# A change to a kernel

A Trainium2 kernel in Tile. Each change is traced through the code before it is run; then its result is given, and at the end why.

## The inputs

The reference program's inputs, by name, type and shape:

~~~text
L0_attn_x: float32 [16, 256, 128]
L0_attn_wq: float32 [128, 128]
L0_attn_bq: float32 [128]
L0_attn_wk: float32 [128, 128]
L0_attn_bk: float32 [128]
L0_attn_wv: float32 [128, 128]
L0_attn_bv: float32 [128]
L0_attn_wo: float32 [128, 128]
L0_attn_bo: float32 [128]
L0_attn_wi1: float32 [64, 128]
L0_attn_bi1: float32 [64]
L0_attn_wi2: float32 [1, 64]
L0_attn_bi2: float32 [1]
L0_ffn_wg: float32 [128, 8]
L0_ffn_w1: float32 [8, 128, 256]
L0_ffn_w3: float32 [8, 128, 256]
L0_ffn_w2: float32 [8, 256, 128]
L1_attn_w_qkv: float32 [128, 3072]
L1_attn_w_out: float32 [1024, 128]
L1_ffn_gate_w: float32 [8, 128]
L1_ffn_w_up: float32 [8, 256, 128]
L1_ffn_w_down: float32 [8, 128, 256]
L1_ffn_expert_bias: float32 [8]
L2_attn_Wq: float32 [128, 128]
L2_attn_Wk: float32 [128, 128]
L2_attn_Wv: float32 [128, 128]
L2_attn_Wqkv: float32 [384, 128]
L2_attn_bqkv: float32 [384]
L2_attn_Wop: float32 [32, 128]
L2_attn_W2: float32 [1, 32]
L2_attn_b2: float32 [1]
L2_ffn_w1_w: float32 [512, 128]
L2_ffn_w1_s: float32 [512]
L2_ffn_w2_w: float32 [512, 128]
L2_ffn_w2_s: float32 [512]
L2_ffn_h1_w: float32 [512, 512]
L2_ffn_h1_s: float32 [512]
L2_ffn_h2_w: float32 [512, 512]
L2_ffn_h2_s: float32 [512]
L2_ffn_w3_w: float32 [128, 512]
L2_ffn_w3_s: float32 [128]
L3_attn_Wq: float32 [128, 1024]
L3_attn_Wk: float32 [128, 1024]
L3_attn_Wv: float32 [128, 1024]
L3_attn_Wo: float32 [1024, 128]
L3_attn_bo: float32 [128]
L3_ffn_kernel: float32 [128, 128]
L3_ffn_bias: float32 [128]
L3_ffn_a: float32 [128, 16]
L3_ffn_b: float32 [16, 128]
~~~

## The kernel

This version passes the check below. Parts that the changes do not touch are left out, as marked.

~~~python
import math
from contextlib import ExitStack
import concourse.bass as bass
import concourse.tile as tile
from concourse import bass_isa, mybir
from concourse.masks import make_identity
from concourse._compat import with_exitstack
F32 = mybir.dt.float32
I32 = mybir.dt.int32
AF = mybir.ActivationFunctionType
ALU = mybir.AluOpType
AX = mybir.AxisListType
PSUM = bass.MemoryType.PSUM
DRAM = bass.MemoryType.DRAM
P = 128
D = 128
T = 4096
CT = 512
NC = T // CT
TT = CT // P
S = 256
EPS = 1e-5
BIG = 1e30
def bcast(ap, axis, n):
    ap = ap.unsqueeze(axis)
    shape = list(ap.shape)
    shape[axis] = n
    return ap.to_broadcast(shape)
class Ctx:
    def __init__(self, ctx, tc):
        self.tc, self.nc = tc, tc.nc
        self.const = ctx.enter_context(tc.tile_pool(name="const", bufs=1))
        self.xp = ctx.enter_context(tc.tile_pool(name="xp", bufs=10))
        self.ps = ctx.enter_context(tc.tile_pool(name="ps", bufs=2, space=PSUM))
        self.n_evac = 0
    def sc(self):
        return self.ps.tile([P, 2, 512], F32, tag="sc", name="sc")
    def tp(self):
        return self.ps.tile([P, 512], F32, tag="tp", name="tp")
    def mm(self):
        return self.ps.tile([P, 512], F32, tag="mm", name="mm")
    def evac(self, out, in_, scale=None, share=(0, 1)):
        on = share[self.n_evac % len(share)]
        self.n_evac += 1
        if on:
            self.nc.scalar.activation(out, in_, AF.Copy, scale=1.0 if scale is None else scale)
        elif scale is None:
            self.nc.vector.tensor_copy(out, in_)
        else:
            self.nc.vector.tensor_scalar(out, in_, scale, None, ALU.mult)
    def load(self, pool, name, shape, src):
        t = pool.tile(shape, F32, name=name)
        self.nc.sync.dma_start(t, src)
        return t
    def column(self, pool, name, vec, n=P):
        k = vec.shape[0] // n
        t = pool.tile([n, k], F32, name=name)
        with self.nc.allow_non_contiguous_dma(reason="a bias vector"):
            self.nc.sync.dma_start(t, vec.rearrange("(k p) -> p k", p=n))
        return t
    def row(self, pool, name, vec):
        t = pool.tile([P, vec.shape[0]], F32, name=name)
        self.nc.sync.dma_start(t, vec.partition_broadcast(P))
        return t
    def layernorm(self, pool, x, xn):
        nc = self.nc
        st = pool.tile([P, TT, 6], F32, tag="ln_st", name="ln_st")
        mv = pool.tile([P, TT, 2], F32, tag="ln_mv", name="ln_mv")
        for t in range(TT):
            nc.vector.bn_stats(st[:, t, :], x[:, t, :])
            nc.vector.bn_aggr(mv[:, t, :], st[:, t, :])
        v = pool.tile([P, TT], F32, tag="ln_v", name="ln_v")
        nc.vector.tensor_scalar(v, mv[:, :, 1], EPS, None, ALU.add)
        yi = pool.tile([P, TT], I32, tag="ln_y", name="ln_y")
        nc.vector.tensor_scalar(yi, v.bitcast(I32), -0.5, float(0x5F3759DF), ALU.mult, ALU.add)
        y = yi.bitcast(F32)
        h = pool.tile([P, TT], F32, tag="ln_h", name="ln_h")
        for _ in range(4):
            nc.vector.scalar_tensor_tensor(h, y, -0.5, y, ALU.mult, ALU.mult)
            nc.vector.tensor_tensor(h, h, v, ALU.mult)
            nc.vector.scalar_tensor_tensor(y, h, 1.5, y, ALU.add, ALU.mult)
        for t in range(TT):
            nc.vector.tensor_scalar(
                xn[:, t, :], x[:, t, :], mv[:, t, 0:1], y[:, t : t + 1], ALU.subtract, ALU.mult
            )
    def transpose4(self, dst, src):
        pt = self.tp()
        for t in range(4):
            self.nc.tensor.transpose(pt[:, t * P : (t + 1) * P], src[:, t, :], self.ident)
        self.evac(dst, pt)
    def sigmoid(self, pool, out, in_, neg_bias=0.0):
        nc = self.nc
        e = pool.tile(list(out.shape), F32, tag="sig_e", name="sig_e")
        nc.scalar.activation(e, in_, AF.Exp, scale=-1.0, bias=neg_bias)
        nc.vector.tensor_scalar(e, e, 1.0, None, ALU.add)
        nc.vector.reciprocal(out, e)
def make_consts(k):
    nc, const = k.nc, k.const
    def full(name, shape, val):
        t = const.tile(shape, F32, name=name)
        nc.gpsimd.memset(t, val)
        return t
    def keep(t, pattern, base, mult, op, fill):
        nc.gpsimd.affine_select(
            out=t, in_=t, pattern=pattern, compare_op=op, fill=fill, base=base, channel_multiplier=mult
        )
    k.ident = const.tile([P, P], F32, name="ident")
    make_identity(nc, k.ident)
    k.causal = full("causal", [P, 384], 0.0)
    keep(k.causal[:, 0:128], [[-1, 128]], 0, 1, ALU.is_ge, 1e9)
    keep(k.causal[:, 128:384], [[-1, 256]], 128, 1, ALU.is_ge, 1e9)
    k.sparse = full("sparse", [P, 384], 0.0)
    keep(k.sparse[:, 0:128], [[-1, 128]], 0, 1, ALU.is_ge, BIG)
    keep(k.sparse[:, 128:384], [[-1, 256]], 128, 1, ALU.is_ge, BIG)
    keep(k.sparse[:, 64:128], [[1, 64]], 64 + 16, -1, ALU.is_ge, BIG)
    keep(k.sparse[:, 192:384], [[1, 192]], 64 + 16 - 128, -1, ALU.is_ge, BIG)
    k.dist = const.tile([P, 384], F32, name="dist")
    nc.gpsimd.iota(k.dist[:, 0:256], [[1, 256]], base=0, channel_multiplier=-1, allow_small_or_imprecise_dtypes=True)
    keep(k.dist[:, 0:256], [[1, 256]], 0, -1, ALU.is_ge, 1e18)
    nc.gpsimd.tensor_copy(k.dist[:, 256:384], k.dist[:, 0:128])
    k.before8 = full("before8", [P, 8, 8], 1.0)
    keep(k.before8, [[1, 8], [-1, 8]], 0, 0, ALU.is_gt, 0.0)
KEEP = 76
NH0 = 16
NE = 8
CAP = 512
HID = 256
def layer0(k, a, x_out, load_next):
    tc, nc = k.tc, k.nc
    with ExitStack() as ctx:
        w = ctx.enter_context(tc.tile_pool(name="w0", bufs=1))
        keepp = ctx.enter_context(tc.tile_pool(name="keep0", bufs=NC))
        one = ctx.enter_context(tc.tile_pool(name="one0", bufs=1))
        p2 = ctx.enter_context(tc.tile_pool(name="p0", bufs=2))
        dram = ctx.enter_context(tc.tile_pool(name="dram0", bufs=1, space=DRAM))
        xn_d = dram.tile([T, D], F32, name="xn_d")
        acc_d = dram.tile([T, D], F32, name="acc_d")
        x_in = a["L0_attn_x"].rearrange("b s d -> (b s) d")
        def full(name, shape, val):
            t = w.tile(shape, F32, name=name)
            nc.gpsimd.memset(t, val)
            return t
        ones = full("ones", [P, P], 1.0)
        ustrict = full("ustrict", [P, P], 1.0)
        nc.gpsimd.affine_select(
            out=ustrict, in_=ustrict, pattern=[[1, P]], compare_op=ALU.is_gt, fill=0.0, base=0, channel_multiplier=-1
        )
        iota = w.tile([P, P], F32, name="iota")
        nc.gpsimd.iota(iota, [[1, P]], base=0, channel_multiplier=0, allow_small_or_imprecise_dtypes=True)
        tokid = w.tile([P, 32], F32, name="tokid")
        nc.gpsimd.iota(tokid, [[P, 32]], base=0, channel_multiplier=1, allow_small_or_imprecise_dtypes=True)
        before = full("before", [P, 2, S], 1.0)
        nc.gpsimd.affine_select(
            out=before, in_=before, pattern=[[P, 2], [-1, S]], compare_op=ALU.is_gt, fill=0.0, base=0,
            channel_multiplier=1,
        )
        hm = full("hm", [P, NH0], 1.0)
        nc.gpsimd.affine_select(
            out=hm, in_=hm, pattern=[[-8, NH0]], compare_op=ALU.is_ge, fill=0.0, base=0, channel_multiplier=1
        )
        nc.gpsimd.affine_select(
            out=hm, in_=hm, pattern=[[8, NH0]], compare_op=ALU.is_ge, fill=0.0, base=7, channel_multiplier=-1
        )
        xns, xnTs = [], []
        for c in range(NC):
            x = k.xp.tile([P, TT, D], F32, tag="x", name="x")
            nc.sync.dma_start(x, x_in[c * CT : (c + 1) * CT, :].rearrange("(t p) d -> p t d", p=P))
            if c == 0:
                wg = k.load(w, "wg", [P, NE], a["L0_ffn_wg"])
            xn = keepp.tile([P, TT, D], F32, tag="xn", name="xn")
            k.layernorm(p2, x, xn)
            nc.sync.dma_start(xn_d[c * CT : (c + 1) * CT, :].rearrange("(t p) d -> p t d", p=P), xn)
            xnT = keepp.tile([P, CT], F32, tag="xnT", name="xnT")
            k.transpose4(xnT, xn)
            xns.append(xn)
            xnTs.append(xnT)
        nc.sync.dma_start(acc_d, x_in)
        wq = k.load(w, "wq", [P, D], a["L0_attn_wqT"])
        wk = k.load(w, "wk", [P, D], a["L0_attn_wkT"])
        wv = k.load(w, "wv", [P, D], a["L0_attn_wvT"])
        wo = k.load(w, "wo", [P, D], a["L0_attn_woT"])
        wi1 = k.load(w, "wi1", [P, 64], a["L0_attn_wi1T"])
        wi2 = k.load(w, "wi2", [64, 1], a["L0_attn_wi2T"])
        wi2r = w.tile([64, P], F32, name="wi2r")
# ... lines 185 to 190 left out
        bo = k.row(w, "bo", a["L0_attn_bo"])
        w1 = k.load(w, "w1", [P, NE, HID], a["L0_ffn_w1"].rearrange("e d h -> d e h"))
        w3 = k.load(w, "w3", [P, NE, HID], a["L0_ffn_w3"].rearrange("e d h -> d e h"))
        w2 = k.load(w, "w2", [P, NE, 2, D], a["L0_ffn_w2"].rearrange("e (c p) d -> p e c d", p=P))
        load_next()
        sc = one.tile([P, NE, 32], F32, name="gate")
        for c in range(NC):
# ... lines 198 to 203 left out
            m = p2.tile([P, TT], F32, tag="g_m", name="g_m")
            nc.vector.tensor_reduce(m, lg, AX.X, ALU.max)
            e = p2.tile([P, TT, NE], F32, tag="g_e", name="g_e")
# ... lines 207 to 213 left out
        thr = one.tile([P, NE], I32, name="thr")
        nc.vector.memset(thr, 0)
        thr_f = thr.bitcast(F32)
        cnt = one.tile([P, NE], F32, name="cnt")
        for bit in range(29, -1, -1):
            cand = p2.tile([P, NE], I32, tag="cand", name="cand")
            nc.vector.tensor_single_scalar(cand, thr, 1 << bit, op=ALU.bitwise_or)
            ge = p2.tile([P, NE, 32], F32, tag="ge", name="ge")
# ... lines 222 to 225 left out
            inc = p2.tile([P, NE], I32, tag="inc", name="inc")
            nc.vector.tensor_scalar(inc, pc[:, :NE], float(CAP), float(1 << bit), ALU.is_ge, ALU.mult)
            nc.vector.tensor_tensor(thr, thr, inc, ALU.bitwise_or)
        def flat(t):
            return t.rearrange("p e t -> p (e t)")
        def prefix(mask):
            pp = k.mm()
            nc.tensor.matmul(pp[:, 0:256], lhsT=ones, rhs=flat(mask), start=True, stop=True)
            nc.tensor.matmul(pp[:, 256:512], lhsT=ustrict, rhs=flat(mask), start=True, stop=True)
            tot = pp[:, 0:256].rearrange("p (e t) -> p e t", e=NE)
            cur = p2.tile([P, NE, 32], F32, tag="pre", name="pre")
            nc.vector.memset(cur[:, :, 0:1], 0.0)
            nc.vector.tensor_copy(cur[:, :, 1:32], tot[:, :, 0:31])
            for step in (1, 2, 4, 8, 16):
                nxt = p2.tile([P, NE, 32], F32, tag="pre", name="pre")
# ... lines 241 to 243 left out
            out = p2.tile([P, NE, 32], F32, tag="prefix", name="prefix")
            nc.vector.tensor_tensor(flat(out), flat(cur), pp[:, 256:512], ALU.add)
            return out
        sel = one.tile([P, NE, 32], F32, name="sel")
        eq = one.tile([P, NE, 32], F32, name="eq")
# ... lines 249 to 253 left out
        need = one.tile([P, NE], F32, name="need")
# ... lines 255 to 260 left out
        fl = one.tile([P, NE, 32], F32, name="fl")
        pm = one.tile([P, NE, 32], F32, name="pm")
        nc.vector.tensor_scalar(fl, pos, 128.0, None, ALU.is_ge)
        for lim in (256.0, 384.0):
            nc.vector.scalar_tensor_tensor(flat(fl), flat(pos), lim, flat(fl), ALU.is_ge, ALU.add)
        nc.vector.scalar_tensor_tensor(flat(pm), flat(fl), -128.0, flat(pos), ALU.mult, ALU.add)
        vals = one.tile([P, NE, 32, 4, 2], F32, name="vals")
        for q in range(4):
            oh = p2.tile([P, NE, 32], F32, tag="ge", name="ohq")
# ... lines 270 to 273 left out
        def attention(c):
            xn, xnT = xns[c], xnTs[c]
            ph = k.mm()
            nc.tensor.matmul(ph[:64, :], lhsT=wi1, rhs=xnT, start=True, stop=True)
            hT = p2.tile([64, CT], F32, tag="hT", name="hT", bufs=1)
            nc.scalar.activation(hT, ph[:64, :], AF.Relu, bias=bi1[:, 0:1])
            pi = k.mm()
            nc.tensor.matmul(pi, lhsT=wi2r, rhs=hT, start=True, stop=True)
            imp = p2.tile([P, CT], F32, tag="imp", name="imp", bufs=1)
            nc.vector.tensor_scalar(imp, pi, bi2[:, 0:1], None, ALU.add)
            pcol = k.tp()
            for t in range(TT):
                nc.tensor.transpose(pcol[:, t : t + 1], imp[0:1, t * P : (t + 1) * P], k.ident[0:1, 0:1])
            col = p2.tile([P, TT], F32, tag="col", name="col")
            nc.vector.tensor_copy(col, pcol[:, :TT])
            r1 = p2.tile([P, TT], F32, tag="r1", name="r1")
            r2 = p2.tile([P, TT], F32, tag="r2", name="r2")
            for t in range(TT):
                seq = imp[:, (t // 2) * S : (t // 2 + 1) * S]
                junk = p2.tile([P, S], F32, tag="junk", name="junk")
                nc.vector.tensor_scalar(
                    junk, seq, col[:, t : t + 1], None, ALU.is_gt, ALU.add, accum_out=r1[:, t : t + 1]
                )
                junk = p2.tile([P, S], F32, tag="junk", name="junk")
# ... lines 298 to 303 left out
            for b in range(2):
                for i in range(2):
                    t = 2 * b + i
                    pick = p2.tile([P, KEEP], F32, tag="pick", name="pick")
                    nc.vector.tensor_scalar(pick, iota[:, :KEEP], r1[:, t : t + 1], None, ALU.is_equal)
                    nc.tensor.matmul(
                        px[:, b * KEEP : (b + 1) * KEEP], lhsT=xn[:, t, :], rhs=pick, start=(i == 0), stop=(i == 1)
                    )
            xsT = p2.tile([P, 2 * KEEP], F32, tag="xsT", name="xsT")
# ... lines 313 to 315 left out
            kT = p2.tile([P, 2 * KEEP], F32, tag="kT", name="kT")
            nc.vector.tensor_scalar(kT, pk[:, : 2 * KEEP], bk[:, 0:1], None, ALU.add)
            pq = k.mm()
            nc.tensor.matmul(pq, lhsT=wq, rhs=xnT, start=True, stop=True)
            qT = p2.tile([P, CT], F32, tag="qT", name="qT", bufs=1)
            nc.scalar.activation(qT, pq, AF.Identity, bias=bq[:, 0:1])
            o = p2.tile([P, TT, D], F32, tag="o", name="o", bufs=1)
            for b in range(2):
                pv = k.mm()
                nc.tensor.matmul(
                    pv[:KEEP, :D], lhsT=xsT[:, b * KEEP : (b + 1) * KEEP], rhs=wv, start=True, stop=True
                )
                v1 = p2.tile([P, NH0, 9], F32, tag="v1", name="v1")
                nc.gpsimd.memset(v1[:KEEP, :, 8:9], 1.0)
                nc.vector.tensor_tensor(
                    v1[:KEEP, :, 0:8], pv[:KEEP, :D].rearrange("p (h d) -> p h d", h=NH0),
                    bv[:KEEP, :].rearrange("p (h d) -> p h d", h=NH0), ALU.add,
                )
                kb = p2.tile([P, NH0, KEEP], F32, tag="kb", name="kb")
                nc.gpsimd.tensor_tensor(
                    kb, bcast(kT[:, b * KEEP : (b + 1) * KEEP], 1, NH0), bcast(hm, 2, KEEP), ALU.mult
                )
                for i in range(2):
                    t = 2 * b + i
                    po = k.mm()
                    for half in range(2):
# ... lines 342 to 349 left out
                        m = p2.tile([P, 2, 4], F32, tag="a_m", name="a_m")
                        nc.vector.tensor_reduce(m, s4, AX.X, ALU.max)
                        e = p2.tile([P, 8, KEEP], F32, tag="a_e", name="a_e")
# ... lines 353 to 356 left out
                        eT = p2.tile([P, 8, P], F32, tag="a_eT", name="a_eT")
# ... lines 358 to 372 left out
                    rs = p2.tile([P, NH0], F32, tag="a_rs", name="a_rs")
# ... lines 374 to 377 left out
            oT = p2.tile([P, CT], F32, tag="oT", name="oT", bufs=1)
            k.transpose4(oT, o)
            pw = k.mm()
            for t in range(TT):
                nc.tensor.matmul(
                    pw[:, t * P : (t + 1) * P], lhsT=oT[:, t * P : (t + 1) * P], rhs=wo, start=True, stop=True
                )
            r = k.xp.tile([P, TT, D], F32, tag="x", name="x")
            nc.vector.tensor_tensor(r, pw.rearrange("p (t d) -> p t d", t=TT), bcast(bo, 1, TT), ALU.add)
            attn_out.append(r)
        def expert(e):
            pix = k.mm()
            for t in range(32):
                oh = p2.tile([P, P], F32, tag="ohp", name="ohp", bufs=4)
                nc.vector.tensor_scalar(oh, iota, pm[:, e, t : t + 1], None, ALU.is_equal)
                nc.tensor.matmul(
                    pix[:8, :P], lhsT=vals[:, e, t, :, :].rearrange("p q v -> p (q v)"), rhs=oh,
                    start=(t == 0), stop=(t == 31),
                )
            ixT = p2.tile([8, P], F32, tag="ixT", name="ixT")
# ... lines 398 to 401 left out
            ids = p2.tile([P, 4], I32, tag="ids", name="ids")
            nc.vector.tensor_copy(ids, ixv[:, :, 0])
            scr = p2.tile([P, 4], F32, tag="scr", name="scr")
            nc.vector.tensor_copy(scr, ixv[:, :, 1])
            xr = p2.tile([P, 4, D], F32, tag="xr", name="xr")
            for q in range(4):
                nc.gpsimd.indirect_dma_start(
                    out=xr[:, q, :], out_offset=None, in_=xn_d,
                    in_offset=bass.IndirectOffsetOnAxis(ap=ids[:, q : q + 1], axis=0),
                )
                nc.vector.tensor_scalar(xr[:, q, :], xr[:, q, :], scr[:, q : q + 1], None, ALU.mult)
            xrT = p2.tile([P, CAP], F32, tag="xrT", name="xrT", bufs=1)
            k.transpose4(xrT, xr)
            g = p2.tile([P, 2, CAP], F32, tag="g", name="g", bufs=1)
            for hc in range(2):
                p1 = k.sc()
                nc.tensor.matmul(p1[:, 0, :], lhsT=w1[:, e, hc * P : (hc + 1) * P], rhs=xrT, start=True, stop=True)
                nc.tensor.matmul(p1[:, 1, :], lhsT=w3[:, e, hc * P : (hc + 1) * P], rhs=xrT, start=True, stop=True)
                sl = p2.tile([P, CAP], F32, tag="sl", name="sl", bufs=1)
                nc.scalar.activation(sl, p1[:, 0, :], AF.Silu)
                nc.vector.tensor_tensor(g[:, hc, :], p1[:, 1, :], sl, ALU.mult)
            py = k.mm()
            for q in range(4):
                for hc in range(2):
                    nc.tensor.matmul(
                        py[:, q * P : (q + 1) * P], lhsT=g[:, hc, q * P : (q + 1) * P], rhs=w2[:, e, hc, :],
                        start=(hc == 0), stop=(hc == 1),
                    )
            y = p2.tile([P, 4, D], F32, tag="y", name="y")
            k.evac(y.rearrange("p q d -> p (q d)"), py)
            for q in range(4):
                nc.gpsimd.indirect_dma_start(
                    out=acc_d, out_offset=bass.IndirectOffsetOnAxis(ap=ids[:, q : q + 1], axis=0),
                    in_=y[:, q, :], in_offset=None, compute_op=ALU.add,
                )
        for c in range(NC):
            attention(c)
            expert(c)
        for c in range(NC):
            xa = p2.tile([P, TT, D], F32, tag="xa", name="xa")
            nc.sync.dma_start(xa, acc_d[c * CT : (c + 1) * CT, :].rearrange("(t p) d -> p t d", p=P))
            nc.gpsimd.tensor_tensor(attn_out[c], attn_out[c], xa, ALU.add)
            x_out.append(attn_out[c])
def attention64(k, wk_, xnT, b, wq, wkk, wv, mask):
    nc = k.nc
    seq = slice(b * S, (b + 1) * S)
    oT = wk_.tile([P, 8, S], F32, tag="oT", name="oT")
    for g in range(4):
        pq = k.mm()
        for i in range(2):
            c0 = (2 * g + i) * P
            nc.tensor.matmul(pq[:, i * S : (i + 1) * S], lhsT=wq[:, c0 : c0 + P], rhs=xnT[:, seq], start=True, stop=True)
        qT = wk_.tile([P, 2, S], F32, tag="qT", name="qT")
        k.evac(qT.rearrange("p i s -> p (i s)"), pq, scale=-0.125, share=(1, 0))
        pk = k.mm()
        for i in range(2):
            c0 = (2 * g + i) * P
            nc.tensor.matmul(pk[:, i * S : (i + 1) * S], lhsT=wkk[:, c0 : c0 + P], rhs=xnT[:, seq], start=True, stop=True)
        kT = wk_.tile([P, 2, S], F32, tag="kT", name="kT")
        k.evac(kT.rearrange("p i s -> p (i s)"), pk, share=(1, 0))
        pv = k.mm()
        for t in range(2):
            t0 = b * S + t * P
            nc.tensor.matmul(
                pv[:, t * S : (t + 1) * S], lhsT=xnT[:, t0 : t0 + P], rhs=wv[:, g * 256 : (g + 1) * 256],
                start=True, stop=True,
            )
        v = wk_.tile([P, 2, 256], F32, tag="v", name="v")
        k.evac(v.rearrange("p t d -> p (t d)"), pv, share=(1, 0))
        sums = wk_.tile([P, 2, 4], F32, tag="sums", name="sums")
        po = k.mm()
        for i in range(2):
# ... lines 474 to 480 left out
            e = wk_.tile([P, 2, 384], F32, tag="e", name="e")
            mn = wk_.tile([P, 4], F32, tag="mn", name="mn")
            for qt, c0, c1 in ((0, 0, 128), (1, 128, 384)):
                for j in range(2):
                    m1 = mn[:, 2 * qt + j : 2 * qt + j + 1]
                    nc.vector.tensor_tensor_reduce(
                        out=e[:, j, c0:c1], in0=ps[:, j, c0:c1], in1=mask[:, c0:c1], scale=1.0, scalar=3e38,
                        op0=ALU.add, op1=ALU.min, accum_out=m1,
                    )
                    nc.scalar.activation(
# ... lines 491 to 493 left out
            for j in range(2):
# ... lines 495 to 497 left out
                eT = wk_.tile([P, 3, P], F32, tag="eT", name="eT", bufs=3)
# ... lines 499 to 506 left out
        o = wk_.tile([P, 2, 256], F32, tag="o", name="o")
        nc.vector.tensor_tensor(
            o.rearrange("p t (h d) -> p (t h) d", d=64), po.rearrange("p (h d) -> p h d", d=64),
            bcast(sums.rearrange("p t h -> p (t h)"), 2, 64), ALU.mult,
        )
        pt = k.tp()
        for i in range(2):
            for t in range(2):
                nc.tensor.transpose(
                    pt[:, i * S + t * P : i * S + (t + 1) * P], o[:, t, i * P : (i + 1) * P], k.ident
                )
        k.evac(oT[:, 2 * g : 2 * g + 2, :].rearrange("p i s -> p (i s)"), pt, share=(1, 0))
    return oT
def normalized(k, wk_, x):
    xn = wk_.tile([P, TT, D], F32, tag="xn", name="xn")
    k.layernorm(wk_, x, xn)
    xnT = wk_.tile([P, CT], F32, tag="xnT", name="xnT")
    k.transpose4(xnT, xn)
    return xnT
def layer1(k, wk_, w, x):
    nc = k.nc
    xnT = normalized(k, wk_, x)
    pg = k.mm()
    for t in range(TT):
        nc.tensor.matmul(
            pg[:, t * NE : (t + 1) * NE], lhsT=xnT[:, t * P : (t + 1) * P], rhs=w["gate"], start=True, stop=True
        )
    s = wk_.tile([P, TT, NE], F32, tag="g_s", name="g_s")
    k.sigmoid(wk_, s, pg[:, : TT * NE].rearrange("p (t e) -> p t e", e=NE))
    bs = wk_.tile([P, TT, NE], F32, tag="g_bs", name="g_bs")
    nc.vector.tensor_tensor(bs, s, bcast(w["ebias"], 1, TT), ALU.add)
    other, own = bcast(bs, 2, NE), bcast(bs, 3, NE)
    r4 = wk_.tile([P, TT, NE, NE], F32, tag="g_r4", name="g_r4", bufs=1)
    q4 = wk_.tile([P, TT, NE, NE], F32, tag="g_q4", name="g_q4", bufs=1)
    nc.vector.tensor_tensor(r4, other, own, ALU.is_equal)
    nc.vector.tensor_tensor(
        r4.rearrange("p t e f -> p t (e f)"), r4.rearrange("p t e f -> p t (e f)"),
        bcast(k.before8.rearrange("p e f -> p (e f)"), 1, TT), ALU.mult,
    )
    nc.vector.tensor_tensor(q4, other, own, ALU.is_gt)
    nc.vector.tensor_tensor(r4, r4, q4, ALU.add)
    rank = wk_.tile([P, TT, NE], F32, tag="g_rk", name="g_rk")
    nc.vector.tensor_reduce(rank, r4, AX.X, ALU.add)
    w2 = wk_.tile([P, TT, NE], F32, tag="g_w2", name="g_w2")
    fr = lambda t: t.rearrange("p t e -> p (t e)")
    nc.vector.scalar_tensor_tensor(fr(w2), fr(rank), 1.5, fr(s), ALU.is_lt, ALU.mult)
    nc.vector.tensor_tensor(w2, w2, w2, ALU.mult)
    acc = k.xp.tile([P, TT, D], F32, tag="x", name="x")
    for b in range(2):
        oT = attention64(k, wk_, xnT, b, w["qkv"][:, 0:1024], w["qkv"][:, 1024:2048], w["qkv"][:, 2048:3072], k.sparse)
        po = k.mm()
        for t in range(2):
            for p in range(8):
                nc.tensor.matmul(
                    po[:, t * P : (t + 1) * P], lhsT=oT[:, p, t * P : (t + 1) * P], rhs=w["out"][:, p, :],
                    start=(p == 0), stop=(p == 7),
                )
        nc.vector.tensor_tensor(
            acc[:, 2 * b : 2 * b + 2, :], po[:, 0:256].rearrange("p (t d) -> p t d", t=2),
            x[:, 2 * b : 2 * b + 2, :], ALU.add,
        )
    for e in range(NE):
        ph = k.sc()
        for hc in range(2):
            nc.tensor.matmul(ph[:, hc, :], lhsT=w["up"][:, e, hc * P : (hc + 1) * P], rhs=xnT, start=True, stop=True)
        r = wk_.tile([P, 2, CT], F32, tag="ff", name="ff_r", bufs=5)
        if e % 2:
            nc.scalar.activation(r, ph, AF.Relu)
        else:
            nc.vector.tensor_scalar(r, ph, 0.0, None, ALU.max)
        h = wk_.tile([P, 2, CT], F32, tag="ff", name="ff_h", bufs=5)
        nc.gpsimd.tensor_tensor(h, r, r, ALU.mult)
        py = k.mm()
        for t in range(TT):
            for hc in range(2):
                nc.tensor.matmul(
                    py[:, t * P : (t + 1) * P], lhsT=h[:, hc, t * P : (t + 1) * P], rhs=w["down"][:, e, hc, :],
                    start=(hc == 0), stop=(hc == 1),
                )
        for t in range(TT):
            nc.vector.scalar_tensor_tensor(
                acc[:, t, :], py[:, t * P : (t + 1) * P], w2[:, t, e : e + 1], acc[:, t, :], ALU.mult, ALU.add
            )
    return acc
NG = 4
DH = 32
HF = 512
def layer2(k, wk_, w, x):
    nc = k.nc
    xnT = normalized(k, wk_, x)
    pq = k.mm()
    nc.tensor.matmul(pq, lhsT=w["q"], rhs=xnT, start=True, stop=True)
    qin = wk_.tile([P, CT], F32, tag="o", name="qin")
    nc.vector.tensor_copy(qin, pq)
    rq = wk_.tile([P, CT], F32, tag="rq", name="rq", bufs=1)
    nc.scalar.activation(rq, qin, AF.Relu)
    ph = k.mm()
    nc.tensor.matmul(ph[:DH, :], lhsT=w["op"], rhs=rq, start=True, stop=True)
    hT = wk_.tile([DH, CT], F32, tag="hT", name="hT", bufs=1)
    nc.vector.tensor_copy(hT, ph[:DH, :])
    pd = k.tp()
    for t in range(TT):
        nc.tensor.matmul(pd[:, t : t + 1], lhsT=hT[:, t * P : (t + 1) * P], rhs=w["w2"], start=True, stop=True)
    dx = wk_.tile([P, TT], F32, tag="dx", name="dx")
    k.sigmoid(wk_, dx, pd[:, :TT], neg_bias=w["nb2"][:, 0:1])
    nc.vector.tensor_scalar(dx, dx, float(S), None, ALU.mult)
    reach = wk_.tile([P, NG, TT], F32, tag="reach", name="reach")
    for g in range(NG):
        nc.vector.tensor_scalar(reach[:, g, :], dx, float(32 << g), None, ALU.add)
    pq = k.mm()
    nc.tensor.matmul(pq, lhsT=w["qkv"][:, 0:P], rhs=qin, start=True, stop=True)
    qT = wk_.tile([P, CT], F32, tag="qT", name="qT2")
    nc.vector.tensor_scalar(qT, pq, w["bqkv"][:, 0:1], -2.0 / math.sqrt(S), ALU.add, ALU.mult)
    pk = k.mm()
    nc.tensor.matmul(pk, lhsT=w["qkv"][:, P : 2 * P], rhs=qin, start=True, stop=True)
    kT = wk_.tile([P, CT], F32, tag="kT", name="kT2")
    nc.scalar.activation(kT, pk, AF.Identity, bias=w["bqkv"][:, 1:2])
    pv = k.mm()
    for t in range(TT):
        nc.tensor.matmul(
            pv[:, t * P : (t + 1) * P], lhsT=qin[:, t * P : (t + 1) * P], rhs=w["qkv"][:, 2 * P : 3 * P],
            start=True, stop=True,
        )
    v = wk_.tile([P, TT, D], F32, tag="v", name="v2")
    nc.vector.tensor_tensor(v, pv.rearrange("p (t d) -> p t d", t=TT), bcast(w["bv"], 1, TT), ALU.add)
    acc = k.xp.tile([P, TT, D], F32, tag="x", name="x")
    for b in range(2):
        po = k.mm()
        sums = wk_.tile([P, 2, NG], F32, tag="sums", name="sums2")
        for gp in range(2):
            ps = k.sc()
            for q0, ks, c0, c1 in ((0, 0, 0, 256), (P, P, 256, 384)):
                for j in range(2):
                    g = 2 * gp + j
                    r = slice(DH * g, DH * g + DH)
                    nc.tensor.matmul(
                        ps[:, j, c0:c1], lhsT=qT[r, b * S + q0 : b * S + q0 + P],
# ... lines 644 to 646 left out
            e = wk_.tile([P, 2, 384], F32, tag="e", name="e2")
            mk = wk_.tile([P, 2, 384], F32, tag="mk", name="mk")
            mn = wk_.tile([P, 4], F32, tag="mn", name="mn2")
            for qt, c0, c1 in ((0, 0, 256), (1, 256, 384)):
                for j in range(2):
# ... lines 652 to 657 left out
                    nc.vector.tensor_tensor_reduce(
                        out=e[:, j, c0:c1], in0=ps[:, j, c0:c1], in1=mk[:, j, c0:c1], scale=1.0, scalar=3e38,
                        op0=ALU.add, op1=ALU.min, accum_out=m1,
                    )
                    nc.scalar.activation(
# ... lines 663 to 665 left out
            for j in range(2):
# ... lines 667 to 669 left out
                    nc.tensor.transpose(pt[:, n * P : (n + 1) * P], e[:, j, n * P : (n + 1) * P], k.ident)
                eT = wk_.tile([P, 3, P], F32, tag="eT", name="eT2", bufs=3)
                k.evac(eT.rearrange("p n q -> p (n q)"), pt[:, :384])
                gs = slice(g * DH, (g + 1) * DH)
                o0 = po[:, g * DH : (g + 1) * DH]
                nc.tensor.matmul(o0, lhsT=eT[:, 0, :], rhs=v[:, 2 * b, gs], start=True, stop=False)
                nc.tensor.matmul(o0, lhsT=eT[:, 1, :], rhs=v[:, 2 * b + 1, gs], start=False, stop=True)
                nc.tensor.matmul(
                    po[:, P + g * DH : P + (g + 1) * DH], lhsT=eT[:, 2, :], rhs=v[:, 2 * b + 1, gs],
                    start=True, stop=True,
                )
        nc.vector.reciprocal(sums, sums)
        o = wk_.tile([P, 2, D], F32, tag="o2", name="o2")
        nc.vector.tensor_tensor(
            o.rearrange("p t (g d) -> p (t g) d", d=DH), po[:, :256].rearrange("p (h d) -> p h d", d=DH),
            bcast(sums.rearrange("p t g -> p (t g)"), 2, DH), ALU.mult,
        )
        nc.gpsimd.tensor_tensor(acc[:, 2 * b : 2 * b + 2, :], o, x[:, 2 * b : 2 * b + 2, :], ALU.add)
    NF = HF // P
    def hidden():
        halves = [wk_.tile([P, 2, CT], F32, tag="ff", name=f"ff_{i}", bufs=5) for i in range(2)]
        return [halves[c // 2][:, c % 2, :] for c in range(NF)]
    ha = hidden()
    for m in range(NF):
        ph = k.sc()
        nc.tensor.matmul(ph[:, 0, :], lhsT=w["f1"][:, m * P : (m + 1) * P], rhs=xnT, start=True, stop=True)
        nc.tensor.matmul(ph[:, 1, :], lhsT=w["f2"][:, m * P : (m + 1) * P], rhs=xnT, start=True, stop=True)
        sl = wk_.tile([P, CT], F32, tag="ff_s", name="ff_s")
        nc.scalar.activation(sl, ph[:, 0, :], AF.Silu, scale=w["s1"][:, m : m + 1])
        nc.vector.scalar_tensor_tensor(ha[m], ph[:, 1, :], w["s2"][:, m : m + 1], sl, ALU.mult, ALU.mult)
    src = ha
    for wh, sh in (("h1", "sh1"), ("h2", "sh2")):
        dst = hidden()
        for m2 in range(NF // 2):
            ph = k.sc()
            for i in range(2):
                m = 2 * m2 + i
                for c in range(NF):
                    nc.tensor.matmul(
                        ph[:, i, :], lhsT=w[wh][:, c, m * P : (m + 1) * P], rhs=src[c],
                        start=(c == 0), stop=(c == NF - 1),
                    )
                nc.scalar.activation(dst[m], ph[:, i, :], AF.Gelu, scale=w[sh][:, m : m + 1])
        src = dst
    py = k.mm()
    for t in range(TT):
        for c in range(NF):
            nc.tensor.matmul(
                py[:, t * P : (t + 1) * P], lhsT=src[c][:, t * P : (t + 1) * P], rhs=w["f3"][:, c, :],
                start=(c == 0), stop=(c == NF - 1),
            )
    y = wk_.tile([P, TT, D], F32, tag="y2", name="y2", bufs=1)
    nc.vector.tensor_tensor(y, py.rearrange("p (t d) -> p t d", t=TT), bcast(w["s3"], 1, TT), ALU.mult)
    nc.vector.tensor_tensor(acc, acc, y, ALU.add)
    return acc
def quantized(k, pool, a):
    nc = k.nc
    kw = k.load(pool, "kw", [P, D], a["L3_ffn_kernel"])
    la = k.load(pool, "la", [16, D], a["L3_ffn_aT"])
    lb = k.load(pool, "lb", [16, D], a["L3_ffn_b"])
    m = pool.tile([P, 1], F32, name="q_m")
    nc.vector.tensor_reduce(m, kw, AX.X, ALU.max, apply_absolute_value=True)
    mx = pool.tile([P, 1], F32, name="q_mx")
    nc.gpsimd.partition_all_reduce(mx, m, P, bass_isa.ReduceOp.max)
    scale = pool.tile([P, 1], F32, name="q_scale")
    nc.vector.tensor_scalar(scale, mx, 1.0 / 7.0, None, ALU.mult)
    inv = pool.tile([P, 1], F32, name="q_inv")
    nc.vector.reciprocal(inv, scale)
    q = pool.tile([P, D], F32, name="q_q")
    nc.vector.tensor_scalar(q, kw, inv[:, 0:1], None, ALU.mult)
    nc.vector.tensor_scalar(q, q, 12582912.0, None, ALU.add)
    nc.vector.tensor_scalar(q, q, 12582912.0, None, ALU.subtract)
    nc.vector.tensor_scalar(q, q, 7.0, -8.0, ALU.min, ALU.max)
    pab = k.mm()
    nc.tensor.matmul(pab[:, :D], lhsT=la, rhs=lb, start=True, stop=True)
    weff = pool.tile([P, D], F32, name="weff")
    nc.vector.tensor_scalar(q, q, scale[:, 0:1], None, ALU.mult)
    nc.vector.tensor_tensor(weff, pab[:, :D], q, ALU.add)
    bias = k.row(pool, "bias3", a["L3_ffn_bias"])
    bo = k.row(pool, "bo3", a["L3_attn_bo"])
    nc.vector.tensor_tensor(bias, bias, bo, ALU.add)
    return weff, bias
def layer3(k, wk_, w, x, out):
    nc = k.nc
    xnT = normalized(k, wk_, x)
    res = k.xp.tile([P, TT, D], F32, tag="x", name="res")
    for b in range(2):
        oT = attention64(k, wk_, xnT, b, w["q"], w["k"], w["v"], k.causal)
        po = k.mm()
        for t in range(2):
            t0 = b * S + t * P
            nc.tensor.matmul(po[:, t * P : (t + 1) * P], lhsT=xnT[:, t0 : t0 + P], rhs=w["eff"], start=True, stop=False)
            for p in range(8):
                nc.tensor.matmul(
                    po[:, t * P : (t + 1) * P], lhsT=oT[:, p, t * P : (t + 1) * P], rhs=w["o"][:, p, :],
                    start=False, stop=(p == 7),
                )
        half = res[:, 2 * b : 2 * b + 2, :]
        nc.vector.tensor_tensor(
            half, po[:, 0:256].rearrange("p (t d) -> p t d", t=2), bcast(w["bias"], 1, 2), ALU.add
        )
        nc.gpsimd.tensor_tensor(half, half, x[:, 2 * b : 2 * b + 2, :], ALU.add)
    nc.sync.dma_start(out.rearrange("(t p) d -> p t d", p=P), res)
@with_exitstack
def tile_kernel(ctx: ExitStack, tc: tile.TileContext, a: dict, out: bass.AP):
    k = Ctx(ctx, tc)
    make_consts(k)
    wp1 = ctx.enter_context(tc.tile_pool(name="w1", bufs=1))
    w1 = {}
    def load1():
        w1["gate"] = k.load(wp1, "gate1", [P, NE], a["L1_ffn_gate_wT"])
        w1["ebias"] = k.row(wp1, "ebias", a["L1_ffn_expert_bias"])
        w1["qkv"] = k.load(wp1, "qkv1", [P, 3072], a["L1_attn_w_qkv"])
        w1["out"] = k.load(wp1, "out1", [P, 8, D], a["L1_attn_w_out"].rearrange("(c p) d -> p c d", p=P))
        w1["up"] = k.load(wp1, "up1", [P, NE, HID], a["L1_ffn_w_upT"].rearrange("e d h -> d e h"))
        w1["down"] = k.load(wp1, "down1", [P, NE, 2, D], a["L1_ffn_w_downT"].rearrange("e (c p) d -> p e c d", p=P))
    xs = []
    layer0(k, a, xs, load1)
    wp = ctx.enter_context(tc.tile_pool(name="w23", bufs=1))
    w2 = {
        "q": k.load(wp, "q2", [P, D], a["L2_attn_WqT"]),
        "op": k.load(wp, "op2", [P, DH], a["L2_attn_WopT"]),
        "w2": k.load(wp, "w22", [DH, 1], a["L2_attn_W2T"]),
        "nb2": k.row(wp, "nb2", a["L2_attn_b2"]),
        "qkv": k.load(wp, "qkv2", [P, 3 * D], a["L2_attn_WqkvT"]),
        "bqkv": k.column(wp, "bqkv", a["L2_attn_bqkv"]),
        "bv": k.row(wp, "bv2", a["L2_attn_bqkv"][2 * D : 3 * D]),
        "f1": k.load(wp, "f1", [P, HF], a["L2_ffn_w1_wT"]),
        "s1": k.column(wp, "s1", a["L2_ffn_w1_s"]),
        "f2": k.load(wp, "f2", [P, HF], a["L2_ffn_w2_wT"]),
        "s2": k.column(wp, "s2", a["L2_ffn_w2_s"]),
        "h1": k.load(wp, "h1", [P, 4, HF], a["L2_ffn_h1_wT"].rearrange("(c p) h -> p c h", p=P)),
        "sh1": k.column(wp, "sh1", a["L2_ffn_h1_s"]),
        "h2": k.load(wp, "h2", [P, 4, HF], a["L2_ffn_h2_wT"].rearrange("(c p) h -> p c h", p=P)),
        "sh2": k.column(wp, "sh2", a["L2_ffn_h2_s"]),
        "f3": k.load(wp, "f3", [P, 4, D], a["L2_ffn_w3_wT"].rearrange("(c p) d -> p c d", p=P)),
        "s3": k.row(wp, "s3", a["L2_ffn_w3_s"]),
    }
    tc.nc.vector.tensor_scalar(w2["nb2"], w2["nb2"], -1.0, None, ALU.mult)
    w3 = {
        "q": k.load(wp, "q3", [P, 1024], a["L3_attn_Wq"]),
        "k": k.load(wp, "k3", [P, 1024], a["L3_attn_Wk"]),
        "v": k.load(wp, "v3", [P, 1024], a["L3_attn_Wv"]),
        "o": k.load(wp, "o3", [P, 8, D], a["L3_attn_Wo"].rearrange("(c p) d -> p c d", p=P)),
    }
    w3["eff"], w3["bias"] = quantized(k, wp, a)
    wk_ = ctx.enter_context(tc.tile_pool(name="work", bufs=2))
    for c in range(NC):
        xs[c] = layer1(k, wk_, w1, xs[c])
    for c in range(NC):
        xs[c] = layer2(k, wk_, w2, xs[c])
    for c in range(NC):
        layer3(k, wk_, w3, xs[c], out[c * CT : (c + 1) * CT, :])
_PLAIN = [
    "L0_attn_x", "L0_attn_bq", "L0_attn_bk", "L0_attn_bv", "L0_attn_bo", "L0_attn_bi1", "L0_attn_bi2",
    "L0_ffn_wg", "L0_ffn_w1", "L0_ffn_w3", "L0_ffn_w2", "L1_attn_w_qkv", "L1_attn_w_out", "L1_ffn_expert_bias",
    "L2_attn_bqkv", "L2_attn_b2", "L2_ffn_w1_s", "L2_ffn_w2_s", "L2_ffn_h1_s", "L2_ffn_h2_s", "L2_ffn_w3_s",
    "L3_attn_Wq", "L3_attn_Wk", "L3_attn_Wv", "L3_attn_Wo", "L3_attn_bo", "L3_ffn_kernel", "L3_ffn_bias", "L3_ffn_b",
]
_TURNED = [
    "L0_attn_wq", "L0_attn_wk", "L0_attn_wv", "L0_attn_wo", "L0_attn_wi1", "L0_attn_wi2", "L1_ffn_gate_w",
    "L1_ffn_w_up", "L1_ffn_w_down", "L2_attn_Wq", "L2_attn_Wqkv", "L2_attn_Wop", "L2_attn_W2", "L2_ffn_w1_w",
    "L2_ffn_w2_w", "L2_ffn_h1_w", "L2_ffn_h2_w", "L2_ffn_w3_w", "L3_ffn_a",
]
def kernel(**inputs):
    import numpy as _np
    import concourse.bacc as _bacc
    import concourse.tile as _tile
    from concourse import mybir as _mybir
    from concourse.bass_utils import run_bass_kernel_spmd as _run
    nc = _bacc.Bacc("TRN2", target_bir_lowering=False, num_devices=1)
    given = {name: _np.asarray(inputs[name]) for name in _PLAIN}
    given |= {f"{name}T": _np.swapaxes(_np.asarray(inputs[name]), -1, -2) for name in _TURNED}
    arrays, args = {}, {}
    for name, v in given.items():
        v = _np.ascontiguousarray(v)
        arrays[f"in_{name}"] = v
        args[name] = nc.dram_tensor(f"in_{name}", v.shape, _mybir.dt.from_np(v.dtype), kind="ExternalInput").ap()
    out = nc.dram_tensor("out_dram", (T, D), _mybir.dt.float32, kind="ExternalOutput").ap()
    with _tile.TileContext(nc) as tc:
        tile_kernel(tc, args, out)
    r = _run(nc, [arrays], core_ids=[0])
    return r.results[0]["out_dram"].reshape(16, 256, 128)
~~~

## The check

Each version is built for the chip and then run in the instruction-level simulator with its race detector on. The run must end, and the outputs must be finite and agree with the reference within bounds. A version can fail by a data race, a semaphore race, a deadlock, NaN or inf, wrong values, a read of memory that it has not written, or a refusal by the build. The simulator fills memory that was never written with NaN and refuses most reads of bytes that still belong to an earlier tile. Tile gives a tile its slot at its first write; tiles of one tag take their slots in the order in which the code first writes them, while other ready work may be reordered; a deadlock over slots is found when the kernel is built.

## Change 1, to the kernel above

~~~diff
--- before.py
+++ after.py
@@ -442,10 +442,9 @@
             nc.sync.dma_start(xa, acc_d[c * CT : (c + 1) * CT, :].rearrange("(t p) d -> p t d", p=P))
             nc.gpsimd.tensor_tensor(attn_out[c], attn_out[c], xa, ALU.add)
             x_out.append(attn_out[c])
-def attention64(k, wk_, xnT, b, wq, wkk, wv, mask):
+def attention64(k, wk_, oT, xnT, b, wq, wkk, wv, mask):
     nc = k.nc
     seq = slice(b * S, (b + 1) * S)
-    oT = wk_.tile([P, 8, S], F32, tag="oT", name="oT")
     for g in range(4):
         pq = k.mm()
         for i in range(2):
@@ -516,16 +515,23 @@
                     pt[:, i * S + t * P : i * S + (t + 1) * P], o[:, t, i * P : (i + 1) * P], k.ident
                 )
         k.evac(oT[:, 2 * g : 2 * g + 2, :].rearrange("p i s -> p (i s)"), pt, share=(1, 0))
-    return oT
+        yield 8.0
 def normalized(k, wk_, x):
     xn = wk_.tile([P, TT, D], F32, tag="xn", name="xn")
     k.layernorm(wk_, x, xn)
     xnT = wk_.tile([P, CT], F32, tag="xnT", name="xnT")
     k.transpose4(xnT, xn)
     return xnT
-def layer1(k, wk_, w, x):
+def weave(lanes):
+    lanes = [[iter(steps), total, 0.0] for steps, total in lanes if total]
+    while lanes:
+        lane = min(lanes, key=lambda v: v[2] / v[1])
+        try:
+            lane[2] += next(lane[0])
+        except StopIteration:
+            lanes.remove(lane)
+def gate1(k, wk_, w, xnT):
     nc = k.nc
-    xnT = normalized(k, wk_, x)
     pg = k.mm()
     for t in range(TT):
         nc.tensor.matmul(
@@ -551,9 +557,14 @@
     fr = lambda t: t.rearrange("p t e -> p (t e)")
     nc.vector.scalar_tensor_tensor(fr(w2), fr(rank), 1.5, fr(s), ALU.is_lt, ALU.mult)
     nc.vector.tensor_tensor(w2, w2, w2, ALU.mult)
-    acc = k.xp.tile([P, TT, D], F32, tag="x", name="x")
+    return w2
+def attention1(k, wk_, w, x, xnT, acc):
+    nc = k.nc
     for b in range(2):
-        oT = attention64(k, wk_, xnT, b, w["qkv"][:, 0:1024], w["qkv"][:, 1024:2048], w["qkv"][:, 2048:3072], k.sparse)
+        oT = wk_.tile([P, 8, S], F32, tag="oT", name="oT")
+        yield from attention64(
+            k, wk_, oT, xnT, b, w["qkv"][:, 0:1024], w["qkv"][:, 1024:2048], w["qkv"][:, 2048:3072], k.sparse
+        )
         po = k.mm()
         for t in range(2):
             for p in range(8):
@@ -565,6 +576,9 @@
             acc[:, 2 * b : 2 * b + 2, :], po[:, 0:256].rearrange("p (t d) -> p t d", t=2),
             x[:, 2 * b : 2 * b + 2, :], ALU.add,
         )
+        yield 3.0
+def moe1(k, wk_, w, w2, xnT, y):
+    nc = k.nc
     for e in range(NE):
         ph = k.sc()
         for hc in range(2):
@@ -584,14 +598,17 @@
                     start=(hc == 0), stop=(hc == 1),
                 )
         for t in range(TT):
-            nc.vector.scalar_tensor_tensor(
-                acc[:, t, :], py[:, t * P : (t + 1) * P], w2[:, t, e : e + 1], acc[:, t, :], ALU.mult, ALU.add
-            )
-    return acc
+            if e == 0:
+                nc.vector.tensor_scalar(y[:, t, :], py[:, t * P : (t + 1) * P], w2[:, t, 0:1], None, ALU.mult)
+            else:
+                nc.vector.scalar_tensor_tensor(
+                    y[:, t, :], py[:, t * P : (t + 1) * P], w2[:, t, e : e + 1], y[:, t, :], ALU.mult, ALU.add
+                )
+        yield 3.5
 NG = 4
 DH = 32
 HF = 512
-def layer2(k, wk_, w, x):
+def layer2(k, wk_, w, x, acc):
     nc = k.nc
     xnT = normalized(k, wk_, x)
     pq = k.mm()
@@ -629,7 +646,7 @@
         )
     v = wk_.tile([P, TT, D], F32, tag="v", name="v2")
     nc.vector.tensor_tensor(v, pv.rearrange("p (t d) -> p t d", t=TT), bcast(w["bv"], 1, TT), ALU.add)
-    acc = k.xp.tile([P, TT, D], F32, tag="x", name="x")
+    yield 5.0
     for b in range(2):
         po = k.mm()
         sums = wk_.tile([P, 2, NG], F32, tag="sums", name="sums2")
@@ -678,6 +695,7 @@
                     po[:, P + g * DH : P + (g + 1) * DH], lhsT=eT[:, 2, :], rhs=v[:, 2 * b + 1, gs],
                     start=True, stop=True,
                 )
+            yield 3.0
         nc.vector.reciprocal(sums, sums)
         o = wk_.tile([P, 2, D], F32, tag="o2", name="o2")
         nc.vector.tensor_tensor(
@@ -697,6 +715,7 @@
         sl = wk_.tile([P, CT], F32, tag="ff_s", name="ff_s")
         nc.scalar.activation(sl, ph[:, 0, :], AF.Silu, scale=w["s1"][:, m : m + 1])
         nc.vector.scalar_tensor_tensor(ha[m], ph[:, 1, :], w["s2"][:, m : m + 1], sl, ALU.mult, ALU.mult)
+        yield 1.7
     src = ha
     for wh, sh in (("h1", "sh1"), ("h2", "sh2")):
         dst = hidden()
@@ -710,6 +729,7 @@
                         start=(c == 0), stop=(c == NF - 1),
                     )
                 nc.scalar.activation(dst[m], ph[:, i, :], AF.Gelu, scale=w[sh][:, m : m + 1])
+                yield 3.5
         src = dst
     py = k.mm()
     for t in range(TT):
@@ -721,7 +741,7 @@
     y = wk_.tile([P, TT, D], F32, tag="y2", name="y2", bufs=1)
     nc.vector.tensor_tensor(y, py.rearrange("p (t d) -> p t d", t=TT), bcast(w["s3"], 1, TT), ALU.mult)
     nc.vector.tensor_tensor(acc, acc, y, ALU.add)
-    return acc
+    yield 3.5
 def quantized(k, pool, a):
     nc = k.nc
     kw = k.load(pool, "kw", [P, D], a["L3_ffn_kernel"])
@@ -754,7 +774,8 @@
     xnT = normalized(k, wk_, x)
     res = k.xp.tile([P, TT, D], F32, tag="x", name="res")
     for b in range(2):
-        oT = attention64(k, wk_, xnT, b, w["q"], w["k"], w["v"], k.causal)
+        oT = wk_.tile([P, 8, S], F32, tag="oT", name="oT")
+        yield from attention64(k, wk_, oT, xnT, b, w["q"], w["k"], w["v"], k.causal)
         po = k.mm()
         for t in range(2):
             t0 = b * S + t * P
@@ -769,6 +790,7 @@
             half, po[:, 0:256].rearrange("p (t d) -> p t d", t=2), bcast(w["bias"], 1, 2), ALU.add
         )
         nc.gpsimd.tensor_tensor(half, half, x[:, 2 * b : 2 * b + 2, :], ALU.add)
+        yield 3.8
     nc.sync.dma_start(out.rearrange("(t p) d -> p t d", p=P), res)
 @with_exitstack
 def tile_kernel(ctx: ExitStack, tc: tile.TileContext, a: dict, out: bass.AP):
@@ -814,12 +836,27 @@
     }
     w3["eff"], w3["bias"] = quantized(k, wp, a)
     wk_ = ctx.enter_context(tc.tile_pool(name="work", bufs=2))
-    for c in range(NC):
-        xs[c] = layer1(k, wk_, w1, xs[c])
-    for c in range(NC):
-        xs[c] = layer2(k, wk_, w2, xs[c])
-    for c in range(NC):
-        layer3(k, wk_, w3, xs[c], out[c * CT : (c + 1) * CT, :])
+    acc1, acc2, y1 = {}, {}, {}
+    def heads(c):
+        if c - 2 >= 0:
+            yield from layer3(k, wk_, w3, acc2[c - 2], out[(c - 2) * CT : (c - 1) * CT, :])
+        if c < NC:
+            yield from attention1(k, wk_, w1, xs[c], xn1[c], acc1[c])
+    def units(c):
+        if 0 <= c - 1 < NC:
+            acc2[c - 1] = k.xp.tile([P, TT, D], F32, tag="x", name="x")
+            yield from layer2(k, wk_, w2, acc1[c - 1], acc2[c - 1])
+        if c < NC:
+            y1[c] = wk_.tile([P, TT, D], F32, tag="y1", name="y1")
+            yield from moe1(k, wk_, w1, gate1(k, wk_, w1, xn1[c]), xn1[c], y1[c])
+    xn1 = {}
+    for c in range(NC + 2):
+        if c < NC:
+            xn1[c] = normalized(k, wk_, xs[c])
+            acc1[c] = k.xp.tile([P, TT, D], F32, tag="x", name="x")
+        weave([(heads(c), 70.0 * (c >= 2) + 70.0 * (c < NC)), (units(c), 52.0 * (1 <= c <= NC) + 28.0 * (c < NC))])
+        if c < NC:
+            tc.nc.gpsimd.tensor_tensor(acc1[c], acc1[c], y1[c], ALU.add)
 _PLAIN = [
     "L0_attn_x", "L0_attn_bq", "L0_attn_bk", "L0_attn_bv", "L0_attn_bo", "L0_attn_bi1", "L0_attn_bi2",
     "L0_ffn_wg", "L0_ffn_w1", "L0_ffn_w3", "L0_ffn_w2", "L1_attn_w_qkv", "L1_attn_w_out", "L1_ffn_expert_bias",
~~~

### Trace

1. The diff, in order.
 - `attention64` takes `oT` as an argument and becomes a generator (`yield 8.0` per g).
 - `weave` is new: it steps the lane with the smallest done/total ratio.
 - `layer1` splits into `gate1`, `attention1`, `moe1`. `acc` becomes two sums, `acc1` and `y1`.
 - `moe1` writes `y` at e == 0 by `tensor_scalar`, then accumulates.
 - `layer2` takes `acc` and yields after its projections, after each gp, and in the feed-forward.
 - `layer3` yields. The tag "oT" is now requested by the callers.
 - `tile_kernel` replaces three loops by one over c in 0..9: layer1 of chunk c, layer2 of c-1 and layer3 of c-2 are interleaved. New tag "y1" in `work`. All three layers share `work` (bufs=2), `xp` (10) and the PSUM tags.

2. Are the new names written before they are read? `xn1[c]` and `acc1[c]` are set before `weave`. `acc2[c-1]` is set in `units(c)` and read by `heads(c+1)`, one iteration later. `y1[c]` is fully written at e == 0, since t covers 0..3 with `w2[:, t, 0:1]`. `acc1[c]` is written over both halves by `attention1`, and the final gpsimd add has SBUF operands only. `NC + 2` = 10 trips give layer3 chunks 0..7 at c = 2..9. At c = 9 `units` has total 0 and is dropped by `if total`. Data flow in the host code is sound.

3. The new `tensor_scalar` reads PSUM `py` with a [P,1] scalar `w2[:, t, 0:1]` in SBUF and writes fp32 SBUF. VectorE may do this. The old accumulation form is unchanged. Nothing to pursue here.

4. Does `xp` (10 slots) suffice? At c = 0: eight xs plus acc1[0] is 9. At c = 1: xs[1..7] (7), acc1[0], acc2[0], acc1[1] is 10, xs[0] having been freed. At c = 2: xs[2..7] (6), acc1[1], acc2[0] is 8; then come first writes. `acc2[1]` is first written after units progress 11/80 = 0.14, `res` near heads progress 32/140 = 0.23, and `acc1[2]` in attention1 after layer3. So acc2[1] is the 9th and res the 10th. `acc1[2]` comes after `layer3` has issued its last read of acc2[0] and its output DMA, so slots come back without needing acc1[2]. The count fits for this trip.

5. Space: "y1" adds 4*128*4 = 2048 bytes per slot, 4 KiB in all. No other tag grows. Left-out lines prevent a total; the growth is small.

6. PSUM tag "mm" (2 slots) across yields. In `layer2`, `po = k.mm()` is held over the yields after gp = 0 and gp = 1. Between these, an attention64 step uses pq, pk, pv in turn and then its `po`. One slot is held by layer2's po, and the other serves pq, pk, pv and po one after another, each evacuated before the next is required. Attention64's `po` is consumed before `yield 8.0`. Some lines of layer2 are left out, but the printed calls leave one slot turning over, provided a slot is taken from those free.

7. Now the tag "xnT", bufs=2, requested by `normalized` for all three layers. Previously each layer's xnT was dead before the third successor was needed in program order. Trip c = 0: xn1[0] only. Trip c = 1: xn1[1], then layer2(0)'s xnT. xn1[0]'s readers (attention1(0), moe1(0), gate1(0)) were all issued in trip 0, so two tiles live in two slots. This trip can proceed.

8. Trip c = 2. `xn1[2] = normalized(...)` is written first and takes one slot; its readers are attention1(2), which follows layer3 in the heads lane, and gate1/moe1(2), which follow layer2 in the units lane. `weave` gets lanes with totals 140 and 80, both at 0.0. `min` returns the first, heads: layer3(0) runs `xnT = normalized(...)`, the second slot, then g = 0 of `attention64`, and yields 8.0, ratio 0.057. Units at 0.0 is next: layer2(1) runs `xnT = normalized(k, wk_, x)`, a third tile of the tag.

9. Question: can that third tile get a slot early enough? Candidates are xn1[2] and layer3(0)'s xnT. The older tiles xn1[1] and layer2(0)'s are already those whose slots were reused.
 - Layer3(0)'s xnT is still read at g = 1..3 of b = 0, at `lhsT=xnT[:, t0 : t0 + P], rhs=w["eff"]`, and throughout b = 1. All of this is written in the code after layer2's first step.
 - xn1[2] is read by attention1(2), written after layer3, and by moe1(2), written after the whole of layer2(1) in its own lane.
 So the `evac(dst, pt)` into the third xnT must wait for readers that come later in the code.

10. Question: may those later readers be moved ahead of it? Tile may reorder ready work, so a wait alone is not a cycle. Follow the "mm" tag. Right after its xnT, layer2(1) executes `pq = k.mm()` and `nc.tensor.matmul(pq, lhsT=w["q"], rhs=xnT, ...)`; that matmul is pq's first write and reads the blocked tile. In layer3's next step g = 1 begins with `pq = k.mm()`, also tag "mm", later in code order. Tiles of one tag are first written in code order, so layer3's g = 1 pq cannot be written before layer2's pq.

11. Close the chain:
 - layer2(1) xnT waits for a slot held by layer3(0)'s xnT or by xn1[2];
 - layer3(0)'s xnT is released only after its remaining reads, the next being the g = 1 matmuls into an "mm" tile;
 - that tile waits for layer2(1)'s pq to be first written;
 - pq's matmul waits for layer2(1)'s xnT.
 The alternative slot, xn1[2], has readers `pg = k.mm()` in gate1 and the mm tiles of attention1, further behind in the same tag order. Neither escapes. More PSUM slots would not matter, as the order itself blocks.

12. Other shared tags, briefly. Layer2's `qT2`, `kT2`, `v2` and `sums2` stay live across yields in two-slot tags, leaving one slot for attention64's own; these are tight yet turn over from free slots. Tag "ff" (5): ha and dst take four, and moe1 comes after layer2 in the same lane. "oT" is used by one lane in sequence. No second cycle is needed for the finding.

13. Ranking: no data fault appears in the printed lines, and the semaphores are Tile's. The cycle in step 11 depends only on code order, two "xnT" slots and the weave order at c = 2, so it holds on every schedule and would be met while the kernel is built, before any value could be wrong. The forecast is a deadlock over the slots of "xnT".

Verdict before the run: it deadlocks (chance of passing: 4 in 100).

### Result

The version deadlocked.

~~~text
DeadlockException: Deadlock detected!
Tile xnT_7649 (needed by I-7655, InstActivation from kernel.py::46) is waiting for a slot of tag 'xnT' (without tag= or offset=, a tile's tag is its name) of pool 'work' (bufs=2); all of that tag's slots are held by xnT_7475, xnT_7515.
If the tiles on a line above must be live at the same time, raise bufs= for their tag or give some of them another tag.
  line 886, in kernel: with _tile.TileContext(nc) as tc:
~~~

## Trying a fix

Steps 8 to 11 found this: xnT_7649, awaited by activation I-7655, fits `layer2(1)`'s tile; xnT_7475 and xnT_7515 fit `xn1[2]` and `layer3(0)`'s, filling bufs=2. The weave keeps three alive per trip, so `normalized` has to supply three slots.

~~~diff
--- before.py
+++ after.py
@@ -520,5 +520,5 @@
     xn = wk_.tile([P, TT, D], F32, tag="xn", name="xn")
     k.layernorm(wk_, x, xn)
-    xnT = wk_.tile([P, CT], F32, tag="xnT", name="xnT")
+    xnT = wk_.tile([P, CT], F32, tag="xnT", name="xnT", bufs=3)
     k.transpose4(xnT, xn)
     return xnT
~~~

A trip requests at most three xnT tiles, and every reader is written before the next trip, so three slots suffice. The third adds 2048 bytes per partition; printed pools alive then rise to about 201 KiB of some 208. Tags "qT", "kT", "v", "sums" and "mm" hold at most two live tiles, "xp" at most ten. Left-out tiles or a miscount hidden by this deadlock remain the risk, judged small. Chance of passing: 91 in 100.

The patched version passed the check.

The run confirms that a third slot ends the deadlock and that no other fault stops this version in the check; it was not run on a chip. The patch cures the fault, adds no order and keeps the whole change, giving up 2048 bytes per partition. "The weave keeps three alive per trip" is too broad: that holds for c = 2 to 7, the other trips needing one or two. No other printed place needs mending.

## Why change 1 failed

The deciding rule is the stated Tile behaviour: tiles of one tag are first written in code order. Other ready work may be reordered, but here neither holder can be freed first: each still has reads into "mm" tiles that the code first writes after `layer2(1)`'s `pq`, and that `pq` needs the waiting tile. In the passing kernel whole layer calls ran one after another, and each xnT had its last reader in the code before a third was requested.

On a chip. The build stops while the instructions are being ordered, so no program exists and nothing reaches a chip.

The trace in hindsight. The forecast was right, by the true cause; steps 8 to 11 decided it. The result settles the question of step 10, whether reordering could free a slot: it could not. The ids fit step 8, the two holders close together and the waiter further on, though the trip itself is not printed. Step 6 and the layer2 part of step 12 rested partly on left-out lines. The xp count of step 4 and the other tags of step 12 went untested in the failing version, since the build stopped first; the patched version leaves them as they were and passed, which bears them out. No second fault showed.

To carry over. When layers that ran in sequence become interleaved generators sharing a pool, count for each tag the tiles that are live at once in the order of the code, those whose readers come after a yield together with the one being requested, and compare with `bufs`. Then check whether a remaining reader of each holder needs a tile whose first write must follow, in the order of its own tag, the waiting tile or a tile that depends on it.
